# A change to a kernel

A Trainium2 kernel in raw Bass. Each change is traced through the code before it is run; then its result is given, and at the end why.

## The inputs

The reference program's inputs, by name, type and shape:

~~~text
x: float32 [3125, 32]
src: int32 [100000]
dst: int32 [100000]
edge_attr_2: float32 [100000, 2]
edge_attr_3: float32 [100000, 3]
edge_weight: float32 [100000]
node_vec1: float32 [3125, 1]
L0_gnn_w1: float32 [1, 64]
L0_gnn_b1: float32 [64]
L0_gnn_w2: float32 [64, 384]
L0_gnn_b2: float32 [384]
L1_gnn_stn1_w: float32 [125, 1, 64]
L1_gnn_stn1_b: float32 [64]
L1_gnn_stn2_w: float32 [125, 64, 64]
L1_gnn_stn2_b: float32 [64]
L1_gnn_stn3_w: float32 [64, 64]
L1_gnn_stn3_b: float32 [64]
L1_gnn_stn4_w: float32 [64, 3]
L1_gnn_stn4_b: float32 [3]
L1_gnn_conv_w: float32 [125, 32, 32]
L1_gnn_conv_b: float32 [32]
L2_gnn_weight: float32 [9, 32, 32]
L2_gnn_root_w: float32 [32, 32]
L2_gnn_root_b: float32 [32]
L3_gnn_W: float32 [32, 32]
L3_gnn_b: float32 [32]
~~~

## The kernel

This version passes the check below. Parts that the changes do not touch are left out, as marked.

~~~python
from contextlib import ExitStack
from math import pi, sqrt
import concourse.bass as bass
from concourse import mybir
F32 = mybir.dt.float32
BF16 = mybir.dt.bfloat16
FP16 = mybir.dt.float16
I32 = mybir.dt.int32
ALU = mybir.AluOpType
ACT = mybir.ActivationFunctionType
AX = mybir.AxisListType
P = 125
N = 3125
E = 100000
T = E // P
NT = N // P
C = 32
GMAX = 8
QW = 782
HW = QW // 2
NP4 = 4 * QW
KN = 125
KR = 100
LB = 100
# ... lines 25 to 35 left out
def build(nc, A, out):
    with ExitStack() as ctx:
        def sb(name, shape, dt=F32):
            return ctx.enter_context(nc.sbuf_tensor(name, shape, dt))
        def sem(name):
            return ctx.enter_context(nc.semaphore(name))
        def dram(name, shape, dt=F32):
            return nc.dram_tensor(name, shape, dt, kind="Internal").ap()
        h0_tab = dram("h0_tab", (N, C + 3))
        z2_tab = dram("z2_tab", (N * KN, 64))
        z3_tab = dram("z3_tab", (N * KR, 64))
        t_tab = dram("t_tab", (N, 3))
        zl2_tab = dram("zl2_tab", (N, 288))
        y3_tab = dram("y3_tab", (N, 34))
        s1_tab = [dram(f"s1_tab{k}", (N + P, 65)) for k in range(8)]
        X = sb("X", [P, NT, C])
        H = sb("H", [P, NT, C])
        srcf = sb("srcf", [P, T])
        dstf = sb("dstf", [P, T])
        src_q, src_r = sb("src_q", [P, T]), sb("src_r", [P, T])
        dst_q, dst_r = sb("dst_q", [P, T]), sb("dst_r", [P, T])
        idx2 = sb("idx2", [P, T, 2], I32)
        idxk = sb("idxk", [P, T], I32)
        idx1s = sb("idx1s", [P, T], I32)
        idx1d = sb("idx1d", [P, T], I32)
        att3 = sb("att3", [P, T, 3])
        basis = sb("basis", [P, T * 9])
        unit = basis[:, 0:T * 5].rearrange("p (t k) -> p t k", k=5)
        basis8 = basis[:, 0:T * 8].rearrange("p (t k) -> p t k", k=8)
        basis9 = basis[:, :].rearrange("p (t k) -> p t k", k=9)
        ident = sb("ident", [128, 128])
        iota_h = sb("iota_h", [P, QW], FP16)
        quads = sb("quads", [P, GMAX, 4, C])
        zeros = sb("zeros", [P, 392], BF16)
# ... lines 70 to 76 stand in the diff
        WORK = 23600
        work = sb("work", [128, WORK])
        ps = ctx.enter_context(nc.psum_tensor("ps", [128, 8, 512], F32))
        at = [0]
        def carve(parts, shape, dt=F32):
            n = 1
            for d in shape:
                n *= d
            words = n if dt in (F32, I32) else (n + 1) // 2
            a = work[0:parts, at[0]:at[0] + words]
            at[0] += words
            assert at[0] <= WORK, at[0]
            if dt != F32:
                a = a.bitcast(dt)
            if len(shape) > 1:
                names = "abcde"[:len(shape)]
                a = a.rearrange("p (%s) -> p %s" % (" ".join(names), " ".join(names)),
                                **{k: d for k, d in zip(names, shape)})
            return a
        def bc(ap, shape):
            return ap.broadcast_to(shape)
        at[0] = 0
        stage_i = carve(LB, [2, NB, P], I32)
        iota_i = carve(P, [QW], I32)
        quads_i = carve(P, [4, C], I32)
# ... lines 102 to 104 left out
        with nc.Block() as block:
            s = {k: sem("set_" + k) for k in ("load", "index", "const", "zero", "zeroed", "float", "turned", "copied", "quad", "step", "unit")}
            @block.sync
            def _(sp):
                for k, a in enumerate(("src", "dst")):
                    sp.dma_start(stage_i[:, k], A[a].rearrange("(b r p) -> r b p", r=LB, p=P)).then_inc(s["index"], 16)
                sp.dma_start(stage3, A["edge_attr_3"].rearrange("(b r p) c -> r b (p c)", r=LB, p=P)).then_inc(s["load"], 16)
                sp.dma_start(X[:, :, :], A["x"].rearrange("(j p) c -> p j c", p=P)).then_inc(s["load"], 16)
                for k, a in enumerate(("L1_gnn_stn1_b", "L1_gnn_stn2_b", "L1_gnn_stn3_b")):
                    sp.dma_start(wbias[:, k:k + 1], A[a].rearrange("(n a) -> n a", a=1)).then_inc(s["load"], 16)
                sp.wait_ge(s["load"], 80)
# ... lines 116 to 120 left out
            def _(gp):
                gp.iota(iota_i, [[1, QW]], base=0, channel_multiplier=0).then_inc(s["const"], 1)
                gp.iota(quads_i, [[1, 4], [0, C]], base=0, channel_multiplier=0).then_inc(s["const"], 1)
# ... lines 124 to 128 left out
            def _(pe):
                pe.wait_ge(s["const"], 4)
                pe.wait_ge(s["float"], 1)
                for k in range(5):
                    if k == 2:
                        pe.wait_ge(s["load"], 80)
                    if k >= 4:
                        pe.wait_ge(s["copied"], k - 3)
                    for b in range(NB):
                        src = stage_f[:, k, b, :] if k < 2 else stage3[:, b, k - 2::3]
                        mm = pe.transpose(ps[0:P, 2 * (k % 4) + b // 4, (b % 4) * LB:(b % 4 + 1) * LB], src, ident[0:LB, 0:LB])
                    mm.then_inc(s["turned"], 1)
            @block.vector
            def _(v):
# ... lines 143 to 147 left out
                v.tensor_copy(quads[:, :, :, :], bc(quads_i[:, None], [P, GMAX, 4, C]))
                v.memset(zeros[:, :], 0.0)
                for k in range(5):
                    v.wait_ge(s["turned"], k + 1)
                    src = ps[0:P, 2 * (k % 4):2 * (k % 4) + 2, 0:4 * LB]
# ... lines 153 to 156 left out
                for f, q, r, i in ((srcf, src_q, src_r, idx1s), (dstf, dst_q, dst_r, idx1d)):
# ... lines 158 to 166 left out
        norm_steps, norm_root = sem("norm_steps"), sem("norm_root")
        def layer_norm(layer):
            s, r, n = norm_steps, norm_root, 9 * layer
            sq = carve(P, [NT, C])
            def vec(v):
                v.tensor_reduce(st1[:, :], X[:, :, :], AX.X, ALU.add).then_inc(s, 1)
                v.wait_ge(s, n + 1)
                v.tensor_scalar(st2[:, :], st1[:, :], 1.0 / C, None, ALU.mult).then_inc(s, 1)
                v.wait_ge(s, n + 2)
                v.tensor_tensor(H[:, :, :], X[:, :, :], bc(st2[:, :, None], [P, NT, C]), ALU.subtract).then_inc(s, 1)
# ... lines 177 to 179 left out
                v.tensor_reduce(st1[:, :], sq, AX.X, ALU.add).then_inc(s, 1)
                v.wait_ge(s, n + 5)
                v.tensor_scalar(st1[:, :], st1[:, :], 1.0 / C, 1e-5, ALU.mult, ALU.add).then_inc(s, 1)
# ... lines 183 to 185 left out
                v.tensor_tensor(H[:, :, :], H[:, :, :], bc(st3[:, :, None], [P, NT, C]), ALU.mult).then_inc(s, 1)
# ... lines 187 to 218 left out
        def two_step(eng, pairs, first, second, lead):
            if first is None:
# ... lines 221 to 224 left out
            first(0, 0)
            if lead == 2:
                first(1, 0)
            with eng.Fori(0, pairs - 1) as i:
                first(*((1, i) if lead == 1 else (0, i + 1)))
                second(0, i)
                first(*((0, i + 1) if lead == 1 else (1, i + 1)))
                second(1, i)
            if lead == 1:
                first(1, pairs - 1)
            second(0, pairs - 1)
            second(1, pairs - 1)
        edge_sems = {k: sem("edge_" + k) for k in ["window", "products", "squared", "onehot"] + [
            f"{k}{x}" for k in ("message", "high", "residual", "middle", "low", "quads", "ready", "scattered",
                                "hidden", "radial", "radial_used") for x in (0, 1)]}
# ... lines 240 to 242 left out
        def edge_phase(name, G, on_act, gathers, F, extra, quad, rest, more):
            at[0] = keep
            PAIRS = T // G // 2
            U = F // 32
            FM = F + (2 if extra == "pair" else 0)
            NPASS = 3 * U + (1 if extra == "pair" else 0)
            s = dict(edge_sems)
            rows, wins = {}, {}
            for key, table, idx, ng, run in gathers:
                rows[key] = carve(P, [2, G * ng, run])
                wins[key] = carve(P, [2, G * ng], I32)
                for x in range(2):
                    s[f"{key}{x}"] = sem(f"{name}_{key}{x}")
# ... lines 256 to 265 left out
            with nc.Block() as block:
                @block.gpsimd
                def _(gp):
                    def gather(x, i):
                        for key, table, idx, ng, run in gathers:
# ... lines 271 to 274 left out
                        for key, table, idx, ng, run in gathers:
                            for k in range(G * ng):
                                gp.indirect_dma_start(rows[key][:, x, k, :], None, table, bass.IndirectOffsetOnAxis(
# ... lines 278 to 285 left out
                def _(v):
                    if "v_begin" in env:
                        env["v_begin"](v)
                    if extra == "pair":
                        v.memset(stat[:, :, 3 * U, :, :], 0.0)
                    by_quad = lambda a: a.rearrange("p g (q c) -> p g q c", c=C)
                    def split(x, i):
                        g = 2 * i + x
                        v.wait_ge(s[f"scattered{x}"], i + 1)
                        v.tensor_tensor(by_quad(ohq[:, x]), quads[:, 0:G], bc(quad[:, bass.ds(g * G, G)][:, :, None, None], [P, G, 4, C]),
# ... lines 296 to 301 left out
                        def spread(k, last=False):
                            for u in range(U):
                                o = v.tensor_tensor(by_quad(stat[:, x, 3 * u + k]), by_quad(ohq[:, x]),
                                                    bc(part[:, x, k, :, None, 32 * u:32 * u + 32], [P, G, 4, C]), ALU.mult)
                            if extra == "pair":
# ... lines 307 to 318 left out
                def _(a):
# ... lines 320 to 331 left out
                    def middle(x, i):
                        a.wait_ge(s[f"residual{x}"], i + 1)
                        a.activation(part[:, x, 1], res, ACT.Copy).then_inc(s[f"middle{x}"], 1)
                    first = env.get("a_first", lambda a, x, i: None)
                    first(a, 0, 0)
                    first(a, 1, 0)
                    high(0, 0)
# ... lines 339 to 347 stand in the diff
                    onehots(1, PAIRS - 1)
                    middle(1, PAIRS - 1)
                @block.tensor
                def _(pe):
                    def scatter(x, i):
                        pe.wait_ge(s[f"ready{x}"], i + 1)
                        for k in range(G):
                            jobs = [(p // 3, stat[:, x, p, k, :]) for p in range(3 * U)]
                            if extra == "pair":
                                jobs.append((U, stat[:, x, 3 * U, k, :]))
                            if extra == "ones":
                                jobs.append((U, ohq[:, x, k, :]))
                            for u, w in jobs:
                                for h in range(2):
                                    mm = pe.matmul(ps[:, 2 * u + h, 0:HW], w, ohr[:, x, k, h * HW:(h + 1) * HW],
                                                   start=False, stop=False, skip_group_check=True)
                        mm.then_inc(s[f"scattered{x}"], 1)
                    for b in range(2 * nacc):
                        mm = pe.matmul(ps[:, b, 0:HW], zeros[:, 0:128], zeros[:, 0:HW], start=True, stop=False, skip_group_check=True)
                        if b < 2:
                            mm.then_inc(s[f"scattered{b}"], 1)
                    first = env.get("pe_first")
                    two_step(pe, PAIRS, first and (lambda x, i: first(pe, x, i)), scatter, 2)
                    for b in range(2 * nacc):
                        pe.matmul(ps[:, b, 0:HW], zeros[:, 0:128], zeros[:, 0:HW], start=False, stop=True, skip_group_check=True)
# ... lines 373 to 376 left out
        def unit_to_rows(eng, bank, dst, row):
            for q in range(4):
                for h in range(2):
                    c0 = q * QW + h * HW
                    o = eng(dst[row:row + 32, c0:c0 + HW], ps[32 * q:32 * q + 32, bank + h, 0:HW])
            return o
        def turn_to_nodes(pe, table, bank):
            for j in range(NT):
                mm = pe.transpose(ps[0:P, bank + j // 16, (j % 16) * 32:(j % 16) * 32 + 32], table[0:32, j * P:(j + 1) * P],
                                  ident[0:32, 0:32])
            return mm
        def nodes_of(bank):
            return ps[0:P, bank:bank + 2, :].rearrange("p b (j c) -> p (b j) c", c=32)[:, 0:NT, :]
        def turn_to_features(pe, nodes):
            for j in range(NT):
                mm = pe.transpose(ps[0:32, j // 4, (j % 4) * P:(j % 4 + 1) * P], nodes[:, j, :], ident[0:P, 0:P])
            return mm
        def copy_features(v, dst):
            v.tensor_copy(dst[0:32, 0:24 * P].rearrange("p (b n) -> p b n", b=6), ps[0:32, 0:6, 0:4 * P])
            return v.tensor_copy(dst[0:32, 24 * P:N], ps[0:32, 6, 0:P])
        at[0] = 0
# ... lines 398 to 400 left out
        after_hats = at[0]
# ... lines 402 to 405 left out
        at[0] = T * 9
        spline_tmp = (carve(P, [T, 3]), corner, frac, carve(P, [T, 2, 2]), carve(P, [T]))
        with nc.Block() as block:
            weights_done = sem("spline1")
            consts_done = sem("spline1_consts")
# ... lines 411 to 436 left out
        at[0] = 0
# ... lines 438 to 442 left out
        assert at[0] <= T * 9
        at[0] = after_hats + P + 2 + T
        turned = carve(P, [2, D1, P])
# ... lines 446 to 450 left out
        with nc.Block() as block:
            s = {f"{k}{x}": sem(f"c1_{k}{x}") for k in ("src_row", "ready", "step", "turned", "copied", "summed", "rows", "index") for x in range(2)}
            s["weight"], s["one"], s["window"] = sem("c1_weight"), sem("c1_one"), sem("c1_window")
            added = [sem(f"c1_added{k}") for k in range(D1)]
# ... lines 455 to 467 left out
            def _(v):
                def group(x, i, first=False):
# ... lines 470 to 472 left out
                    if not first:
# ... lines 474 to 484 left out
                    v.tensor_reduce(first_rank[:, x], ranked, AX.X, ALU.max).then_inc(s[f"step{x}"], 1)
# ... lines 486 to 497 left out
            def _(pe):
                def turn(x, i):
                    pe.wait_ge(s[f"ready{x}"], i + 1)
                    for k in range(D1):
                        mm = pe.matmul(ps[0:KN, 2 * x + k // 4, (k % 4) * P:(k % 4 + 1) * P], bask[:, x, k, :], eq[:, x, k, :],
                                       start=True, stop=True, skip_group_check=True)
                    mm.then_inc(s[f"turned{x}"], 1)
                def multiply(x, i):
                    pe.wait_ge(s[f"copied{x}"], i + 1)
                    pe.wait_ge(s[f"rows{x}"], i + 1)
                    for k in range(D1):
                        pe.matmul(ps[0:P, 4 + x, 64 * k:64 * k + 64], turned[:, x, k, :], w1, start=True, stop=True, skip_group_check=True)
                        mm = pe.matmul(ps[0:P, 6 + x, k:k + 1], eq[:, x, k, :], one, start=True, stop=True, skip_group_check=True)
                    mm.then_inc(s[f"summed{x}"], 1)
                pe.wait_ge(s["weight"], 16)
                pe.wait_ge(s["one"], 1)
                for x in range(2):
                    pe.sem_inc(s[f"rows{x}"], 1)
                two_step(pe, PAIRS1, turn, multiply, 1)
            @block.scalar
            def _(a):
                def copy_turned(x, i):
                    a.wait_ge(s[f"turned{x}"], i + 1)
                    for h in range(2):
                        o = a.activation(turned[:, x, 4 * h:4 * h + 4, :], ps[0:KN, 2 * x + h, 0:4 * P].rearrange("p (g e) -> p g e", g=4), ACT.Copy)
                    o.then_inc(s[f"copied{x}"], 1)
                def rows(x, i, first=False):
                    a.wait_ge(s[f"summed{x}"], i + 1)
                    if not first:
                        for k in range(D1):
                            a.wait_ge(added[k], 32 * i + (16 * x - 16))
                    a.activation(sums[:, x, :, 64], ps[0:P, 6 + x, 0:D1], ACT.Copy)
                    a.activation(sums[:, x, :, 0:64], ps[0:P, 4 + x, :].rearrange("p (g f) -> p g f", g=D1), ACT.Copy).then_inc(s[f"rows{x}"], 1)
# ... lines 531 to 544 left out
            def _(gp):
                def add(x, i, first=False):
# ... lines 547 to 552 left out
                    for k in range(D1):
                        if not first:
                            gp.wait_ge(added[k], 32 * i + 16 * x)
                            gp.nop(nofuse=True)
                        gp.indirect_dma_start(s1_tab[k], bass.IndirectOffsetOnAxis(ap=win1[:, x, k:k + 1], axis=0), sums[:, x, k, :], None,
                                              compute_op=ALU.add).then_inc(added[k], 16)
# ... lines 559 to 563 left out
                for k in range(D1):
                    gp.wait_ge(added[k], 16 * (T // D1))
        def spline_conv(env):
# ... lines 567 to 569 left out
            def message(v, env, x, i):
# ... lines 571 to 585 left out
                v.tensor_reduce(msg[:, x], prod.rearrange("p g k f -> p g f k"), AX.X, ALU.add).then_inc(s[f"message{x}"], 1)
            env["message"] = message
        def elu(s, table, rows, bias):
            low = carve(rows, [NP4])
            def sca(a, start):
                a.wait_ge(s, start)
                a.activation(table[0:rows, :], table[0:rows, :], ACT.Identity, bias=bias).then_inc(s, 1)
                a.wait_ge(s, start + 2)
                a.activation(low, low, ACT.Exp).then_inc(s, 1)
            def vec(v, start):
                v.wait_ge(s, start + 1)
                v.tensor_scalar(low, table[0:rows, :], 0.0, None, ALU.min).then_inc(s, 1)
                v.wait_ge(s, start + 3)
                v.tensor_scalar(table[0:rows, :], table[0:rows, :], 0.0, None, ALU.max).then_inc(s, 1)
                v.wait_ge(s, start + 4)
                v.scalar_tensor_tensor(table[0:rows, :], low, -1.0, table[0:rows, :], ALU.add, ALU.add).then_inc(s, 1)
            return sca, vec
        at[0] = 0
# ... lines 604 to 607 left out
        at[0] = 0
        with nc.Block() as block:
            s = {k: sem("n1_" + k) for k in ("load", "sum", "mean", "turned", "copied", "elu")}
            elu_a, elu_v = elu(s["elu"], nodeT, 64, wbias[:, 0:1])
            @block.sync
            def _(sp):
                for k in range(D1):
                    sp.dma_start(parts[:, k], s1_tab[k][0:N, :].rearrange("(j p) c -> p j c", p=P)).then_inc(s["load"], 16)
                sp.wait_ge(s["load"], 16 * D1)
            @block.vector
            def _(v):
                n = [0]
                def done(ins):
                    ins.then_inc(s["sum"], 1)
                    n[0] += 1
                    v.wait_ge(s["sum"], n[0])
                v.wait_ge(s["load"], 16 * D1)
# ... lines 625 to 631 left out
                v.wait_ge(s["turned"], 1)
                v.tensor_copy(nodeT[0:64, 0:24 * P].rearrange("p (b n) -> p b n", b=6), ps[0:64, 0:6, 0:4 * P])
                v.tensor_copy(nodeT[0:64, 24 * P:N], ps[0:64, 6, 0:P])
                v.memset(nodeT[0:64, N:NP4], 0.0).then_inc(s["copied"], 1)
                v.tensor_scalar(mean, bc(rdeg[:, :, None], [P, NT, 64]), 1.0, None, ALU.mult).then_inc(s["mean"], 1)
                v.wait_ge(s["turned"], 2)
                v.tensor_copy(rdegT[0:64, 0:24 * P].rearrange("p (b n) -> p b n", b=6), ps[0:64, 0:6, 0:4 * P])
                v.tensor_copy(rdegT[0:64, 24 * P:N], ps[0:64, 6, 0:P])
                v.memset(rdegT[0:64, N:NP4], 1.0).then_inc(s["copied"], 1)
                v.wait_ge(s["copied"], 2)
                v.sem_inc(s["elu"], 1)
                elu_v(v, 1)
            @block.tensor
            def _(pe):
                for k in range(2):
# ... lines 647 to 649 left out
                    for j in range(NT):
                        mm = pe.transpose(ps[0:64, j // 4, (j % 4) * P:(j % 4 + 1) * P], mean[:, j, :], ident[0:P, 0:P])
                    mm.then_inc(s["turned"], 1)
# ... lines 653 to 655 left out
        table_sems = {k: sem("table_" + k) for k in ("product", "out_a", "out_v", "high", "residual", "middle", "low", "placed_a",
                                               "placed_v")}
        def table_block(name, F, weight, z_tab, paired, more_v=None):
# ... lines 659 to 661 left out
            half = [3 * (len(cuts) - 1), per]
            KH = 50 if paired else 75
            W = 2 * F if paired else F
            BANKS = 5
# ... lines 666 to 673 left out
            at[0] = 0
            wst = carve(128, [len(stacks), KN * F], BF16)
            hp_at = at[0]
            hst = carve(128, [len(passes), NP4], BF16)
            zst_at = at[0]
            zst = carve(P, [100 if paired else KN, W])
            at[0] = zst_at
            wraw = carve(F, [KN * F])
            at[0] = zst_at
            h_res, h_part = carve(F, [NP4]), carve(F, [3, NP4], BF16)
            at[0] = hp_at
# ... lines 685 to 691 left out
            with nc.Block() as block:
                s = dict(table_sems, **{k: sem(name + "_" + k) for k in ("weight", "stored0", "stored1")})
                outs = ("out_a", "out_v")
                @block.sync
                def _(sp):
                    sp.dma_start(wraw.rearrange("i (k o) -> i k o", k=KN), weight.rearrange("k i o -> i k o")).then_inc(s["weight"], 16)
                    with sp.Fori(0, NT) as j:
                        for h in range(2):
                            for e in range(2):
                                sp.wait_ge(s[outs[e]], j * (per // 2) + (3 + (half[h] + 1 - e) // 2))
                            sp.nop(nofuse=True)
                            rows = slice(0, KH) if h == 0 else slice(KH, zst.shape[1])
                            for first, many in ((0, 112), (112, P - 112)):
                                sp.dma_start(z[bass.ds(j * P + first, many), rows, :], zst[first:first + many, rows, :]
                                             ).then_inc(s[f"stored{h}"], 16)
                    for h in range(2):
                        sp.wait_ge(s[f"stored{h}"], 32 * NT)
                @block.tensor
                def _(pe):
                    for e in outs:
                        pe.sem_inc(s[e], 3)
# ... lines 713 to 715 left out
                    with pe.Fori(0, NT) as j:
                        for c, (k0, a, b) in enumerate(chunks):
                            pe.wait_ge(s[outs[(c - BANKS) % 2]], j * (per // 2) + ((c - BANKS) // 2 + 4))
                            for n, p in enumerate(passes):
                                K = len(p) * F
                                mm = pe.matmul(ps[0:P, c % BANKS, 0:(b - a) * F], hst[0:K, n, bass.ds(j * P, P)],
                                               wst[0:K, side[n], (25 * k0 + a) * F:(25 * k0 + b) * F],
                                               start=n == 0, stop=n == len(passes) - 1, skip_group_check=True)
                            mm.then_inc(s["product"], 1)
                def copy_out(eng, copy, e, j, first):
                    free = 0
                    for c, (k0, a, b) in enumerate(chunks):
                        if c % 2 != e:
                            continue
                        while not first and free < 2 and k0 >= (0, 2 if paired else 3)[free]:
                            eng.wait_ge(s[f"stored{free}"], 32 * j)
                            free += 1
                        eng.wait_ge(s["product"], j * per + (c + 1))
                        src = ps[0:P, c % BANKS, 0:(b - a) * F].rearrange("p (k f) -> p k f", f=F)
# ... lines 735 to 783 left out
        edge_phase("e2", 4, 2, (("z", z2_tab, idx2[:, :, :].rearrange("p t k -> p (t k)"), 2, 7 * 64),), 64, None, src_q, src_r, spline_conv)
        at[0] = 0
        w3, w4, h3 = carve(64, [64]), carve(65, [3]), carve(65, [NP4])
        with nc.Block() as block:
            s = {k: sem("n2_" + k) for k in ("load", "sum0", "sum1", "elu", "h3", "product", "ones", "t", "tn", "stored")}
# ... lines 789 to 791 left out
            def _(sp):
# ... lines 793 to 795 left out
                sp.dma_start(w3, A["L1_gnn_stn3_w"]).then_inc(s["load"], 16)
                sp.dma_start(w4[0:64, :], A["L1_gnn_stn4_w"]).then_inc(s["load"], 16)
                sp.dma_start(w4[64:65, :], A["L1_gnn_stn4_b"].rearrange("(a n) -> a n", a=1)).then_inc(s["load"], 16)
                sp.wait_ge(s["tn"], 1)
                sp.dma_start(t_tab.rearrange("(j p) c -> p j c", p=P), tn[:, :, :]).then_inc(s["stored"], 16)
                sp.wait_ge(s["stored"], 16)
            @block.scalar
            def _(a):
                unit_to_rows(lambda o, i: a.activation(o, i, ACT.Copy), 0, nodeT, 0).then_inc(s["sum0"], 1)
                elu_a(a, 1)
                a.wait_ge(s["product"], 1)
                a.activation(h3[0:64, :].rearrange("p (b n) -> p b n", b=8), ps[0:64, :, 0:HW], ACT.Copy).then_inc(s["h3"], 1)
                elu3_a(a, 1)
            @block.tensor
            def _(pe):
                pe.wait_ge(s["load"], 48)
                pe.wait_ge(s["elu"], 6)
                for b in range(8):
                    mm = pe.matmul(ps[0:64, b, 0:HW], w3, nodeT[0:64, b * HW:(b + 1) * HW], start=True, stop=True)
                mm.then_inc(s["product"], 1)
                pe.wait_ge(s["ones"], 1)
                pe.wait_ge(s["h3"], 6)
                for j in range(NT):
                    mm = pe.matmul(ps[0:P, 0, 3 * j:3 * j + 3], h3[:, j * P:(j + 1) * P], w4, start=True, stop=True)
                mm.then_inc(s["t"], 1)
            @block.vector
            def _(v):
                v.memset(h3[64:65, :], 1.0).then_inc(s["ones"], 1)
                unit_to_rows(lambda o, i: v.tensor_copy(o, i), 2, nodeT, 32).then_inc(s["sum1"], 1)
                v.wait_ge(s["sum0"], 1)
                v.wait_ge(s["sum1"], 1)
                v.tensor_tensor(nodeT[0:64, :], nodeT[0:64, :], rdegT[:, :], ALU.mult).then_inc(s["elu"], 1)
                elu_v(v, 1)
                elu3_v(v, 1)
                v.wait_ge(s["t"], 1)
                v.tensor_copy(tn[:, :, :], ps[0:P, 0, 0:3 * NT].rearrange("p (j c) -> p j c", c=3)).then_inc(s["tn"], 1)
# ... lines 832 to 838 stand in the diff
        w2all = carve(65, [384])
        norm2, square = carve(P, [T]), carve(P, [T])
        with nc.Block() as block:
            vec_norm, sca_norm = layer_norm(0)
            s = {k: sem("l0_" + k) for k in ("weights", "unit", "root", "store", "mix")}
            @block.sync
            def _(sp):
# ... lines 846 to 850 left out
                sp.dma_start(h0_tab[:, 0:C].rearrange("(j p) c -> p j c", p=P), H[:, :, :]).then_inc(s["store"], 16)
                sp.dma_start(h0_tab[:, C:C + 3].rearrange("(j p) c -> p j c", p=P), tn[:, :, :]).then_inc(s["store"], 16)
                sp.wait_ge(s["store"], 32)
            @block.scalar
            def _(a):
                sca_norm(a)
                a.wait_ge(s["unit"], 5)
                a.activation(square, norm2, ACT.Sqrt).then_inc(s["root"], 1)
            @block.vector
            def _(v):
                vec_norm(v)
                v.memset(hid[64:65, :, :], 1.0)
# ... lines 863 to 871 left out
                v.wait_ge(s["root"], 1)
# ... lines 873 to 879 left out
                m1 = w2mix[:, 0:256].rearrange("h (r u x w) -> h r u x w", r=2, u=8, x=2)
                m2 = w2mix[:, 256:384].rearrange("h (r u w) -> h r u w", r=2, u=8)
                v.tensor_scalar(m1[:, 0, :, 0, :], w01[:, 0], PATH_00, None, ALU.mult)
                v.tensor_scalar(m1[:, 0, :, 1, :], w01[:, 1], PATH_01, None, ALU.mult)
                v.tensor_scalar(m1[:, 1, :, 0, :], w01[:, 2], PATH_10, None, ALU.mult)
                v.tensor_scalar(m1[:, 1, :, 1, :], w11[:, :, :, 2], PATH_11_2, None, ALU.mult)
                v.tensor_scalar(m2[:, 1], w11[:, :, :, 1], PATH_11_1, None, ALU.mult)
                v.tensor_scalar(m2[:, 0], w11[:, :, :, 2], -PATH_11_2 / 3.0, None, ALU.mult).then_inc(s["mix"], 1)
                v.wait_ge(s["mix"], 1)
                v.scalar_tensor_tensor(m2[:, 0], w11[:, :, :, 0], PATH_11_0, m2[:, 0], ALU.mult, ALU.add)
        def layer0(env):
# ... lines 891 to 901 stand in the diff
            def sp_prog(sp):
                for x in range(2):
                    sp.dma_start(wrow[:, x, :], we[:, x * G * P:(x + 1) * G * P].broadcast_to([64, G * P])
                                 ).then_inc(s[f"weight_row{x}"], 16)
                with sp.Fori(1, PAIRS) as i:
                    for x in range(2):
                        sp.wait_ge(s[f"hidden{x}"], i)
                        sp.nop(nofuse=True)
                        sp.dma_start(wrow[:, x, :], we[:, bass.ds((2 * i + x) * (G * P), G * P)].broadcast_to([64, G * P])
# ... lines 911 to 930 stand in the diff
                n = [0]
                per = 7
                def done(ins):
                    ins.then_inc(s["products"], 1)
                    n[0] += 1
                    v.wait_ge(s["products"], g * per + n[0])
                rows = env["rows"]["h"][:, x]
                f1 = rows[:, :, 8:32].rearrange("p g (w o) -> p g w o", o=3)
                r = unit[:, bass.ds(g * G, G), :]
                v.wait_ge(s[f"h{x}"], 16 * G * i + 16 * G)
# ... lines 941 to 960 stand in the diff
                hu = red[:, :, 40:64].rearrange("p g (u o) -> p g u o", o=3)
                qu = red[:, :, 8:16]
                v.tensor_copy(env["msg"][:, x, :, 0:8], red[:, :, 0:8])
                v.tensor_copy(hx[:, :, :, 0:3], hu)
                v.tensor_tensor(c3, bc(qu[:, :, :, None], [P, G, 8, 3]), bc(r[:, :, None, 0:3], [P, G, 8, 3]), ALU.mult)
                done(v.tensor_copy(hx[:, :, :, 3:5], hu[:, :, :, 0:2]))
                v.tensor_tensor(c1, bc(r[:, :, None, 1:4], [P, G, 8, 3]), hx[:, :, :, 2:5], ALU.mult)
                done(v.tensor_tensor(c2, bc(r[:, :, None, 2:5], [P, G, 8, 3]), hx[:, :, :, 1:4], ALU.mult))
                v.tensor_tensor(c3, c3, gu, ALU.add)
                done(v.tensor_tensor(c1, c1, c2, ALU.subtract))
                a3 = att3[:, bass.ds(g * G, G), :]
                v.wait_ge(s[f"t{x}"], 16 * G * i + 16 * G)
                done(v.tensor_tensor(a3, a3, env["rows"]["t"][:, x], ALU.add))
                v.tensor_tensor(a3, a3, rows[:, :, 32:35], ALU.subtract)
                v.tensor_tensor(env["msg"][:, x, :, 8:32].rearrange("p g (u o) -> p g u o", o=3), c1, c3, ALU.add
# ... lines 976 to 989 stand in the diff
            @block.scalar
            def _(a):
                unit_to_rows(lambda o, i: a.activation(o, i, ACT.Copy), 0, nodeT, 0).then_inc(s["sum"], 1)
                sca_norm(a)
            @block.tensor
# ... lines 995 to 1011 stand in the diff
                spline_weights(v, s["spline"], 1, att3[:, :, :], True, spline_tmp)
                v.wait_ge(s["features"], 1)
                copy_features(v, nodeT)
        table_block("z3", 32, A["L1_gnn_conv_w"], z3_tab, True)
        keep = 0
        edge_phase("e3", 8, 4, (("z", z3_tab, idxk[:, :], 1, 7 * 64),), 32, None, src_q, src_r, spline_conv)
        at[0] = 0
        cb = carve(P, [C])
        wl2 = carve(33, [320])
        zl = carve(P, [NT, 288])
        root = carve(P, [NT, C])
# ... lines 1023 to 1025 left out
        with nc.Block() as block:
            vec_norm, sca_norm = layer_norm(2)
            s = {k: sem("n4_" + k) for k in ("load", "sum", "mean", "turned", "added", "features", "product", "copied",
                                              "stored", "att", "att_in", "hat")}
            @block.sync
            def _(sp):
                zero_edge_sems(sp)
                sp.dma_start(stage2, A["edge_attr_2"].rearrange("(b r p) c -> r b (p c)", r=LB, p=P)).then_inc(s["load"], 16)
                sp.dma_start(cb, A["L1_gnn_conv_b"].rearrange("(a n) -> a n", a=1).broadcast_to([P, C])).then_inc(s["load"], 16)
                sp.dma_start(wl2[0:32, 0:288].rearrange("i (k o) -> i k o", k=9), A["L2_gnn_weight"].rearrange("k i o -> i k o")
                             ).then_inc(s["load"], 16)
                sp.dma_start(wl2[0:32, 288:320], A["L2_gnn_root_w"]).then_inc(s["load"], 16)
                sp.dma_start(wl2[32:33, 288:320], A["L2_gnn_root_b"].rearrange("(a n) -> a n", a=1)).then_inc(s["load"], 16)
                sp.wait_ge(s["copied"], NT)
                sp.dma_start(zl2_tab.rearrange("(j p) c -> p j c", p=P), zl).then_inc(s["stored"], 16)
                sp.wait_ge(s["stored"], 16)
            @block.scalar
            def _(a):
                unit_to_rows(lambda o, i: a.activation(o, i, ACT.Copy), 0, nodeT, 0).then_inc(s["sum"], 1)
                sca_norm(a)
            @block.tensor
            def _(pe):
                pe.wait_ge(s["mean"], 1)
                turn_to_nodes(pe, nodeT, 4).then_inc(s["turned"], 1)
                pe.wait_ge(norm_steps, 27)
                turn_to_features(pe, H).then_inc(s["turned"], 1)
                pe.wait_ge(s["features"], 1)
                pe.wait_ge(s["load"], 80)
                for j in range(NT):
                    if j >= 8:
                        pe.wait_ge(s["copied"], j - 7)
                    pe.matmul(ps[0:P, j % 8, 0:320], nodeT[0:33, j * P:(j + 1) * P], wl2, start=True, stop=True).then_inc(s["product"], 1)
                pe.wait_ge(s["copied"], NT)
                for k in range(2):
                    for b in range(NB):
                        mm = pe.transpose(ps[0:P, 2 * k + b // 4, (b % 4) * LB:(b % 4 + 1) * LB], stage2[:, b, k::2], ident[0:LB, 0:LB])
                    mm.then_inc(s["att"], 1)
            @block.vector
            def _(v):
                v.wait_ge(s["sum"], 1)
                v.tensor_tensor(nodeT[0:32, :], nodeT[0:32, :], rdegT[0:32, :], ALU.mult).then_inc(s["mean"], 1)
                v.wait_ge(s["load"], 80)
                v.tensor_tensor(X[:, :, :], X[:, :, :], bc(cb[:, None, :], [P, NT, C]), ALU.add).then_inc(s["added"], 1)
                v.wait_ge(s["added"], 1)
                v.wait_ge(s["turned"], 1)
                v.tensor_tensor(X[:, :, :], X[:, :, :], nodes_of(4), ALU.add).then_inc(s["added"], 1)
                v.wait_ge(s["added"], 2)
# ... lines 1073 to 1075 left out
                v.wait_ge(s["turned"], 2)
                copy_features(v, nodeT).then_inc(s["features"], 1)
                for j in range(NT):
                    v.wait_ge(s["product"], j + 1)
                    v.tensor_copy(root[:, j, :], ps[0:P, j % 8, 288:320])
                    v.tensor_copy(zl[:, j, :], ps[0:P, j % 8, 0:288]).then_inc(s["copied"], 1)
                for k in range(2):
                    v.wait_ge(s["att"], k + 1)
                    v.tensor_copy(att2[:, :, k].rearrange("p (a b) -> p a b", a=2), ps[0:P, 2 * k:2 * k + 2, 0:4 * LB]).then_inc(s["att_in"], 1)
# ... lines 1085 to 1099 left out
                v.tensor_copy(H[:, :, :], root)
        def nine_kernels(env):
            msg, s, G, rows = env["msg"], env["s"], env["G"], env["rows"]["z"]
            prods = carve(P, [2, G * 9, C])
            def message(v, env, x, i):
                g = 2 * i + x
                weights = basis9[:, bass.ds(g * G, G), :].rearrange("p g k -> p (g k)")
                prod = prods[:, x]
                v.wait_ge(s[f"z{x}"], 16 * G * i + 16 * G)
                v.tensor_tensor(prod, rows[:, x].rearrange("p g (k f) -> p (g k) f", k=9), bc(weights[:, :, None], [P, G * 9, C]),
                                ALU.mult).then_inc(s["products"], 1)
                v.wait_ge(s["products"], g + 1)
# ... lines 1112 to 1125 stand in the diff
                sp.dma_start(mask, A["node_vec1"]).then_inc(s["load"], 16)
                sp.wait_ge(s["table"], 1)
                sp.dma_start(y3_tab.rearrange("(j p) c -> p j c", p=P), y3).then_inc(s["stored"], 16)
                sp.wait_ge(s["stored"], 16)
            @block.scalar
            def _(a):
                unit_to_rows(lambda o, i: a.activation(o, i, ACT.Copy), 0, nodeT, 0).then_inc(s["sum"], 1)
                a.wait_ge(s["dis"], 1)
                a.activation(dis_m, dis, ACT.Sqrt).then_inc(s["root"], 1)
                sca_norm(a)
            @block.tensor
# ... lines 1137 to 1146 stand in the diff
                v.wait_ge(s["root"], 1)
                v.reciprocal(dis, dis_m).then_inc(s["dis"], 1)
                v.wait_ge(s["dis"], 2)
                v.scalar_tensor_tensor(dis, deg_s[:, :], 0.0, dis, ALU.is_gt, ALU.mult).then_inc(s["dis"], 1)
                v.wait_ge(s["dis"], 3)
                v.wait_ge(s["load"], 16)
                v.tensor_tensor(dis_m, dis, mask, ALU.mult).then_inc(s["dis"], 1)
                v.wait_ge(s["rd"], 2)
                v.wait_ge(s["turned"], 1)
                v.tensor_tensor(H[:, :, :], nodes_of(4), bc(rd[:, :, None], [P, NT, C]), ALU.mult).then_inc(s["added"], 1)
                v.wait_ge(s["added"], 2)
                v.tensor_tensor(X[:, :, :], X[:, :, :], H[:, :, :], ALU.add).then_inc(s["added"], 1)
                v.wait_ge(s["added"], 3)
# ... lines 1160 to 1162 left out
                v.tensor_scalar(H[:, :, :], H[:, :, :], -big, big, ALU.max, ALU.min).then_inc(s["guard"], 1)
                v.wait_ge(s["guard"], 1)
                v.wait_ge(s["dis"], 4)
                v.tensor_copy(y3[:, :, 32], dis)
                v.tensor_copy(y3[:, :, 33], dis_m)
                v.tensor_tensor(y3[:, :, 0:32], H[:, :, :], bc(dis_m[:, :, None], [P, NT, C]), ALU.mult).then_inc(s["table"], 1)
        def plain(env):
            G = env["G"]
# ... lines 1171 to 1174 left out
        edge_phase("e5", 8, 3, (("y", y3_tab, idx1d[:, :], 1, 34),), 32, "pair", src_q, src_r, plain)
        at[0] = 0
        dis2, dis_2, num, den, zero = (carve(P, [NT]) for _ in range(5))
        wl3, b3 = carve(32, [C]), carve(P, [C])
        res = carve(P, [NT, C])
        with nc.Block() as block:
            s = {k: sem("n6_" + k) for k in ("load", "sum", "pair", "turned", "step", "root", "ratio", "features", "product",
                                              "out", "stored")}
            @block.sync
            def _(sp):
                sp.dma_start(wl3, A["L3_gnn_W"]).then_inc(s["load"], 16)
                sp.dma_start(b3, A["L3_gnn_b"].rearrange("(a n) -> a n", a=1).broadcast_to([P, C])).then_inc(s["load"], 16)
                sp.wait_ge(s["out"], 3)
                sp.dma_start(out.rearrange("(j p) c -> p j c", p=P), X[:, :, :]).then_inc(s["stored"], 16)
                sp.wait_ge(s["stored"], 16)
            @block.scalar
            def _(a):
                unit_to_rows(lambda o, i: a.activation(o, i, ACT.Copy), 0, nodeT, 0).then_inc(s["sum"], 1)
                a.wait_ge(s["step"], 1)
                a.activation(dis_2, dis2, ACT.Sqrt).then_inc(s["root"], 1)
            @block.tensor
            def _(pe):
                pe.wait_ge(s["sum"], 1)
                turn_to_nodes(pe, nodeT, 4).then_inc(s["turned"], 1)
                pe.wait_ge(s["pair"], 1)
                turn_to_nodes(pe, rdegT, 6).then_inc(s["turned"], 1)
                pe.wait_ge(s["ratio"], 1)
                turn_to_features(pe, H).then_inc(s["turned"], 1)
                pe.wait_ge(s["features"], 1)
                pe.wait_ge(s["load"], 32)
                for j in range(NT):
                    mm = pe.matmul(ps[0:P, j // 16, (j % 16) * 32:(j % 16) * 32 + 32], nodeT[0:32, j * P:(j + 1) * P], wl3,
                                   start=True, stop=True)
                mm.then_inc(s["product"], 1)
            @block.vector
            def _(v):
# ... lines 1211 to 1215 left out
                unit_to_rows(lambda o, i: v.tensor_copy(o, i), 2, rdegT, 0).then_inc(s["pair"], 1)
                done(v.tensor_scalar(dis2, deg_s[:, :], 1.0, None, ALU.max))
                v.wait_ge(s["root"], 1)
                done(v.reciprocal(dis2, dis_2))
                done(v.scalar_tensor_tensor(dis2, deg_s[:, :], 0.0, dis2, ALU.is_gt, ALU.mult))
                v.wait_ge(s["turned"], 2)
                pair = nodes_of(6)
                done(v.tensor_reduce(num, pair[:, :, 0:6:2], AX.X, ALU.add))
                done(v.tensor_reduce(den, pair[:, :, 1:6:2], AX.X, ALU.add))
# ... lines 1225 to 1229 left out
                done(v.tensor_tensor(H[:, :, :], nodes_of(4), bc(dis2[:, :, None], [P, NT, C]), ALU.mult))
                done(v.tensor_tensor(H[:, :, :], H[:, :, :], bc(num[:, :, None], [P, NT, C]), ALU.mult))
                done(v.tensor_tensor(H[:, :, :], H[:, :, :], bc(den[:, :, None], [P, NT, C]), ALU.mult))
                done(v.tensor_scalar(zero, zero, -1.0, 1.0, ALU.mult, ALU.add))
                v.tensor_tensor(H[:, :, :], H[:, :, :], bc(zero[:, :, None], [P, NT, C]), ALU.mult).then_inc(s["ratio"], 1)
                v.wait_ge(s["turned"], 3)
                copy_features(v, nodeT).then_inc(s["features"], 1)
                v.wait_ge(s["load"], 32)
                v.tensor_tensor(X[:, :, :], X[:, :, :], bc(b3[:, None, :], [P, NT, C]), ALU.add).then_inc(s["out"], 1)
                v.wait_ge(s["product"], 1)
                v.wait_ge(s["out"], 1)
                v.tensor_tensor(X[:, :, :], X[:, :, :], nodes_of(0), ALU.add).then_inc(s["out"], 2)
# ... lines 1242 to 1245 left out
def kernel(**inputs):
# ... lines 1247 to 1261 left out
    out = nc.dram_tensor("out_0", (N, C), _mybir.dt.float32, kind="ExternalOutput").ap()
# ... lines 1263 to 1265 left out
~~~

## The check

Each version is built for the chip and then run in the instruction-level simulator with its race detector on. The run must end, and the outputs must be finite and agree with the reference within bounds. A version can fail by a data race, a semaphore race, a deadlock, NaN or inf, wrong values, a read of memory that it has not written, or a refusal by the build. The simulator fills memory that was never written with NaN and refuses most reads of bytes that still belong to an earlier tile. The race detector takes semaphore waits and drains, with what follows from them, as order. Queue order serves between TensorE's matmuls and transposes, except in the row-tile case below; on another engine it does not order a compute instruction's write after an earlier compute instruction's read, whatever the distance. It also counts as data races, when nothing orders them, two engines on one PSUM bank and 32-partition quadrant, reads included; two matmuls from different row tiles of one tiling mode into one bank and quadrant; and two Pool instructions in which different Q7 cores both read or both write the same 16 partitions, the cores being counted from each operand's start partition. A wait on an engine's compute instruction covers its earlier compute instructions. Most reads of SBUF or PSUM bytes last written under another tensor's name are refused, padding included.

## Change 1, to the kernel above

~~~diff
--- before.py
+++ after.py
@@ -70,7 +70,6 @@
         nodeT = sb("nodeT", [65, NP4])
         rdegT = sb("rdegT", [64, NP4])
         deg_s = sb("deg_s", [P, NT])
-        deg_d = sb("deg_d", [P, NT])
         tn = sb("tn", [P, NT, 3])
         st1, st2, st3 = sb("st1", [P, NT]), sb("st2", [P, NT]), sb("st3", [P, NT])
         wbias = sb("wbias", [64, 4])
@@ -339,9 +338,9 @@
                     onehots(0, 0)
                     with a.Fori(0, PAIRS - 1) as i:
                         for x, y, j in ((0, 1, i), (1, 0, i + 1)):
+                            first(a, x, i + 1)
                             middle(x, i)
                             high(y, j)
-                            first(a, x, i + 1)
                             onehots(y, j)
                     middle(0, PAIRS - 1)
                     high(1, PAIRS - 1)
@@ -832,7 +831,7 @@
         at[0] = 0
         w2mix = carve(65, [384])
         w1c = carve(64, [2])
-        G0 = 4
+        G0 = 8
         hid = carve(65, [2, G0 * P])
         wrow = carve(64, [2, G0 * P])
         keep = at[0]
@@ -891,11 +890,14 @@
             s, name, G, PAIRS = env["s"], env["name"], env["G"], env["PAIRS"]
             x16 = carve(P, [G, 16])
             dots = carve(P, [G, 8, 3])
+            prod1_at = at[0]
             prod1 = carve(P, [G, 16, 16])
             prod2 = carve(P, [G, 16, 3, 8])
             red = carve(P, [G, 64])
+            end, at[0] = at[0], prod1_at
             hx = carve(P, [G, 8, 5])
             c1, c2, c3 = carve(P, [G, 8, 3]), carve(P, [G, 8, 3]), carve(P, [G, 8, 3])
+            at[0] = end
             for x in range(2):
                 s[f"weight_row{x}"] = sem(f"weight_row{x}")
             we = A["edge_weight"].rearrange("(a n) -> a n", a=1)
@@ -911,20 +913,20 @@
                                      ).then_inc(s[f"weight_row{x}"], 16)
             def hidden(a, x, i):
                 a.wait_ge(s[f"weight_row{x}"], 16 * i + 16)
-                a.wait_ge(s[f"radial{x}"], 2 * i + 2)
+                a.wait_ge(s[f"radial{x}"], (G // 2) * i + G // 2)
                 a.activation(hid[0:64, x, :], wrow[:, x, :], ACT.Relu, bias=w1c[:, 1:2], scale=w1c[:, 0:1]
                              ).then_inc(s[f"hidden{x}"], 1)
             def radial(pe, x, i):
                 pe.wait_ge(s[f"hidden{x}"], i + 1)
-                for half in range(2):
-                    pe.wait_ge(s[f"radial_used{half}"], 2 * i + (x + 1))
-                    for k in (2 * half, 2 * half + 1):
-                        mm = pe.matmul(ps[0:P, 4 + k, 0:384], hid[:, x, k * P:(k + 1) * P], w2mix, start=True, stop=True,
+                for pair in range(G // 2):
+                    pe.wait_ge(s[f"radial_used{pair % 2}"], (2 * i + x) * (G // 4) + (pair // 2 + 1))
+                    for k in (2 * pair, 2 * pair + 1):
+                        mm = pe.matmul(ps[0:P, 4 + k % 4, 0:384], hid[:, x, k * P:(k + 1) * P], w2mix, start=True, stop=True,
                                        skip_group_check=True)
                     mm.then_inc(s[f"radial{x}"], 1)
             def v_begin(v):
                 for x in range(2):
-                    v.sem_inc(s[f"radial{x}"], 2)
+                    v.sem_inc(s[f"radial{x}"], G // 2)
                     v.sem_inc(s[f"radial_used{x}"], 1)
             def message(v, env, x, i):
                 g = 2 * i + x
@@ -941,20 +943,21 @@
                 v.tensor_copy(x16[:, :, 0:8], rows[:, :, 0:8])
                 done(v.tensor_tensor(dots, f1, bc(r[:, :, None, 0:3], [P, G, 8, 3]), ALU.mult))
                 done(v.tensor_reduce(x16[:, :, 8:16], dots, AX.X, ALU.add))
-                for half in range(2):
-                    t2 = slice(2 * half, 2 * half + 2)
-                    v.wait_ge(s[f"radial{x}"], 2 * i + (3 + half))
-                    rad = ps[0:P, 4 + 2 * half:6 + 2 * half, :]
+                for pair in range(G // 2):
+                    t2 = slice(2 * pair, 2 * pair + 2)
+                    v.wait_ge(s[f"radial{x}"], (G // 2) * i + (G // 2 + pair + 1))
+                    bank = 4 + 2 * (pair % 2)
+                    rad = ps[0:P, bank:bank + 2, :]
                     v.tensor_tensor(prod1[:, t2], rad[:, :, 0:256].rearrange("p t (r c) -> p t r c", c=16),
                                     bc(x16[:, t2, None, :], [P, 2, 16, 16]), ALU.mult)
                     for t in range(2):
-                        k = 2 * half + t
+                        k = 2 * pair + t
                         o = v.tensor_tensor(prod2[:, k], bc(rad[:, t, 256:384].rearrange("p (r c) -> p r c", c=8)[:, :, None, :],
                                                             [P, 16, 3, 8]),
                                             bc(f1[:, k].rearrange("p w o -> p o w")[:, None, :, :], [P, 16, 3, 8]), ALU.mult)
-                    o.then_inc(s[f"radial_used{half}"], 1)
+                    o.then_inc(s[f"radial_used{pair % 2}"], 1)
                 for half in range(2):
-                    v.wait_ge(s[f"radial_used{half}"], g + 2)
+                    v.wait_ge(s[f"radial_used{half}"], g * (G // 4) + (G // 4 + 1))
                 v.tensor_reduce(red[:, :, 0:16], prod1, AX.X, ALU.add)
                 done(v.tensor_reduce(red[:, :, 16:64], prod2.rearrange("p g r o w -> p g (r o) w"), AX.X, ALU.add))
                 gu = red[:, :, 16:40].rearrange("p g (u o) -> p g u o", o=3)
@@ -976,14 +979,13 @@
                                 ).then_inc(s[f"message{x}"], 1)
                 assert n[0] == per
             env.update(sp=sp_prog, a_first=hidden, v_begin=v_begin, pe_first=radial, message=message)
-        edge_phase("e0", G0, 3, (("h", h0_tab, idx1s[:, :], 1, C + 3), ("t", t_tab, idx1d[:, :], 1, 3)),
-                   32, "ones", dst_q, dst_r, layer0)
+        edge_phase("e0", G0, 6, (("h", h0_tab, idx1s[:, :], 1, C + 3), ("t", t_tab, idx1d[:, :], 1, 3)),
+                   32, None, dst_q, dst_r, layer0)
         at[0] = 0
         spline_tmp = (carve(P, [T, 3]), carve(P, [T, 3]), carve(P, [T, 3, 2]), carve(P, [T, 2, 2]), carve(P, [T]))
-        degT = carve(32, [NP4])
         with nc.Block() as block:
             vec_norm, sca_norm = layer_norm(1)
-            s = {k: sem("n0_" + k) for k in ("sum", "deg", "turned", "features", "spline")}
+            s = {k: sem("n0_" + k) for k in ("sum", "turned", "features", "spline")}
             @block.sync
             def _(sp):
                 zero_edge_sems(sp)
@@ -995,17 +997,13 @@
             def _(pe):
                 pe.wait_ge(s["sum"], 1)
                 turn_to_nodes(pe, nodeT, 4).then_inc(s["turned"], 1)
-                pe.wait_ge(s["deg"], 1)
-                turn_to_nodes(pe, degT, 6).then_inc(s["turned"], 1)
                 pe.wait_ge(norm_steps, 18)
                 turn_to_features(pe, H).then_inc(s["features"], 1)
             @block.vector
             def _(v):
-                unit_to_rows(lambda o, i: v.tensor_copy(o, i), 2, degT, 0).then_inc(s["deg"], 1)
+                v.wait_ge(s["turned"], 1)
+                v.tensor_tensor(X[:, :, :], X[:, :, :], nodes_of(4), ALU.add).then_inc(s["turned"], 1)
                 v.wait_ge(s["turned"], 2)
-                v.tensor_copy(deg_d[:, :], nodes_of(6)[:, :, 0])
-                v.tensor_tensor(X[:, :, :], X[:, :, :], nodes_of(4), ALU.add).then_inc(s["turned"], 1)
-                v.wait_ge(s["turned"], 3)
                 vec_norm(v)
                 v.tensor_scalar(att3[:, :, :], att3[:, :, :], 0.0, 1.0, ALU.max, ALU.min).then_inc(s["spline"], 1)
                 v.wait_ge(s["spline"], 1)
@@ -1112,14 +1110,15 @@
                 v.tensor_reduce(msg[:, x], prod.rearrange("p (g k) f -> p g f k", k=9), AX.X, ALU.add).then_inc(s[f"message{x}"], 1)
             env["message"] = message
         keep = 0
-        edge_phase("e4", 8, 5, (("z", zl2_tab, idx1s[:, :], 1, 288),), 32, None, dst_q, dst_r, nine_kernels)
+        edge_phase("e4", 8, 5, (("z", zl2_tab, idx1s[:, :], 1, 288),), 32, "ones", dst_q, dst_r, nine_kernels)
         at[0] = 0
         mask = carve(P, [NT])
         dis, dis_m, rd = carve(P, [NT]), carve(P, [NT]), carve(P, [NT])
         y3 = carve(P, [NT, 34])
+        degT = carve(32, [NP4])
         with nc.Block() as block:
             vec_norm, sca_norm = layer_norm(3)
-            s = {k: sem("n5_" + k) for k in ("load", "sum", "turned", "rd", "root", "dis", "added", "guard", "table", "stored")}
+            s = {k: sem("n5_" + k) for k in ("load", "sum", "deg", "turned", "rd", "root", "dis", "added", "guard", "table", "stored")}
             @block.sync
             def _(sp):
                 zero_edge_sems(sp)
@@ -1137,10 +1136,14 @@
             def _(pe):
                 pe.wait_ge(s["sum"], 1)
                 turn_to_nodes(pe, nodeT, 4).then_inc(s["turned"], 1)
+                pe.wait_ge(s["deg"], 1)
+                turn_to_nodes(pe, degT, 6).then_inc(s["turned"], 1)
             @block.vector
             def _(v):
                 v.tensor_scalar(dis, deg_s[:, :], 1.0, None, ALU.max).then_inc(s["dis"], 1)
-                v.tensor_scalar(rd, deg_d[:, :], 1.0, None, ALU.max).then_inc(s["rd"], 1)
+                unit_to_rows(lambda o, i: v.tensor_copy(o, i), 2, degT, 0).then_inc(s["deg"], 1)
+                v.wait_ge(s["turned"], 2)
+                v.tensor_scalar(rd, nodes_of(6)[:, :, 0], 1.0, None, ALU.max).then_inc(s["rd"], 1)
                 v.tensor_tensor(X[:, :, :], X[:, :, :], H[:, :, :], ALU.add).then_inc(s["added"], 1)
                 v.wait_ge(s["rd"], 1)
                 v.reciprocal(rd, rd).then_inc(s["rd"], 1)
~~~

### Trace

1. The hunks in order.
 - `deg_d` goes.
 - In `edge_phase`, ACT issues `first(a, x, i + 1)` before `middle(x, i)`.
 - `G0` goes from 4 to 8, so `hid` and `wrow` double.
 - In `layer0`, `hx, c1, c2, c3` now lie over `prod1`.
 - `hidden`, `radial`, `v_begin` and `message` count pairs (four per group) on PSUM banks 4-7, with `radial*` and `radial_used*` recounted.
 - e0 has 6 one-hots on ACT and `extra` None.
 - n0 drops `degT`, `deg` and one `turned` step.
 - e4 takes `"ones"`.
 - n5 gains `degT`, semaphore `deg` and a second transpose into banks 6-7.

2. Counts of `radial_used`. `v_begin` gives each 1. PE `radial(0,0)`: pairs 0 and 1 wait for 1; pair 2 waits for `0*2 + 2` = 2 on used0, which `message(0,0)` pair 0 gives; pair 3 likewise on used1. `radial(1,0)` pair 0 waits for 1*2+1 = 3, given by pair 2 of `message(0,0)`. For g = 99 (x=1, i=49) pair 3 waits for 200, and the supply is 1 + 99*2 + 1 = 200. The closing V wait is 2g+3, equal to 1+2g+2. Exact throughout.

3. Counts of `radial`. Seed 4. `message(x,i)` pair p waits for 4i+5+p, which only matmul pair p of trip i supplies. `hidden(x,i)` waits for 4i+4, meaning all four pairs of trip i-1, so PE has finished with `hid[:, x]`. At i=0 the seed alone meets it, since PE itself still waits on `hidden`. No other increment can satisfy these waits early.

4. Banks. `4 + k % 4` with k = 2,3 hits banks 6,7, matching V's `bank = 4 + 2*(pair % 2)`. The rewrite of 4,5 by pair 2 comes after the increment on the last `prod2` product of pair 0, and a wait on it covers the earlier `prod1` product. PE writing one pair while V reads the other is on different banks. Scatter holds banks 0 and 1 (U=1). No collision.

5. Does PE's new dependence on the same group's message deadlock? PE runs `radial(0,i+1)` before `scatter(0,i)`, and cannot finish it until V has entered `message(0,i+1)`. V's loop is among the left-out lines; ACT's printed order, and the old ACT order (where `middle(0,0)` preceded `hidden(0,1)`), fit message(0,0), then message(1,i), split(0,i), message(0,i+1), split(1,i).
 Under that: split(0,0) and split(1,0) wait on PE only for the zeroing increments. message(0,1) feeds radial(0,1), then PE runs scatter(0,0), then radial(1,1), which message(1,1) drains; split(0,1) needs scatter(0,0), already passed. message(0,2) needs PE past scatter(1,0), whose ready comes from split(1,0), before message(1,1) on V. A middle trip repeats this, and the last has no further radial. It advances.

6. ACT in the same loop: `first(0, i+1)` needs radial(0,i) whole, hence message(0,i) through its second pair. `high(0,i)` stands earlier on ACT and, judging from the message/high chain, already follows message(0,i). `first(1,i+1)` comes after `high(1,i)` in the same way. `middle(0,i)` is then held up only by a `weight_row` DMA, and that DMA waits on `hidden0 >= i+1`, already issued. The last trip calls first with 49, which `Fori(1, PAIRS)` supplies.

7. Overlay on `prod1`: 320 + 3*192 = 896 words inside 2048. Does the write of `hx` overtake the reduce of `prod1`? The reduce of `prod2` after it is wrapped in `done(...)`, whose wait covers both. Does the next message's `prod1` product overwrite `c1` or `c3` while the final add reads them? That add has no V wait of its own, but the next message's `done(v.tensor_tensor(dots, ...))` waits on a later V instruction and covers it. `hx` columns 0:3 and 3:5 are both written before being read. The order of steps within `c1, c2, c3` is as printed, seven `done` calls, `per = 7`.

8. Space for e0 in 4-byte words. Kept: 384+2+2000+2000 = 4386. Rows and windows: 560+16+48+16 = 640. Operands whose carves are left out, sized from their use: msg 512, stat 3072, ohr 6256, ohq 1024, part 768, res 256, together 11888. Layer: 128+192+2048+3072+512 = 5952. Sum 22866 against 23600, so 734 words (2936 bytes) remain. Without the overlay it would be 23762, which accounts for the overlay's purpose. The unseen carves could add something, but nothing printed shows it.

9. Data slices: T=800 gives PAIRS=50; the gather waits 16*8*i+128 match eight DMAs per table. `we` is cut at (2i+x)*1000. `hid` row 64 is memset across both halves at the new width. `radial` output is 384 fp32, within one bank.

10. n0: PE gives `turned` 1, V waits for it, adds X, gives 2 and waits for 2. The features transposes into banks 0-6 wait on `norm_steps` 18, after V's read of bank 4, and on `sum` for ACT's reads. Removed waits served only `degT`.

11. e4 with `"ones"`: `nine_kernels` uses no PSUM, and both phases use `dst_q, dst_r`, so the degree is the same count. `nacc` is computed on a left-out line; its loop zeroes the banks, as it did for e0's "ones". ohq is read by PE after `ready`, in a scatter whose increment guards reuse.

12. n5: V copies banks 2,3 while ACT copies 0,1; PE writes 4,5 after `sum`, then 6,7 after `deg`. V's read `nodes_of(6)[:, :, 0]` waits for `turned` 2, an fp32 PSUM read, legal for VectorE. `degT` has all 32 rows and 3128 columns written before the transposes. PE needs ACT's `sum`, and ACT needs `dis` 1 only afterwards, which V increments first, so no cycle. `rd` counts stay 1, 2. The printed uses of `deg_d` are all replaced.

13. Weighing: no fault is found. The riskiest new access is the `prod1`/`c1` overlay, closed by the `dots` `done` wait; the next is PE blocking inside `radial`, which advances given V's lead-one order. Residual doubt lies in the 734-word margin and the unseen lines. The forecast is a pass.

Verdict before the run: it passes the check (chance of passing: 82 in 100).

### Result

The version passed the check.

## Why change 1 passed

A near version failed with a data race:

~~~text
RaceCondition: Single-core race (core 0)
WRITE(work) without proper synchronization with prior op READ(work) which is DVE instruction #4318, but this WRITE is only synchronized with DVE instructions through #4316.
Prior Instruction I-2537 : DVE TensorTensor out=[dt.float32@work_set+5034:[[23600, 125], [32, 8], [1, 24]]] in=[dt.float32@work_set+17433:[[23600, 125], [1, 192]], dt.float32@work_set+18137:[[23600, 125], [1, 192]]] op=AluOpType.add  update:S[edge_message0]++1
[cut]
~~~

From that version to this one:

~~~diff
--- before.py
+++ after.py
@@ -895,8 +895,7 @@
             prod2 = carve(P, [G, 16, 3, 8])
             red = carve(P, [G, 64])
-            c1 = dots
             end, at[0] = at[0], prod1_at
             hx = carve(P, [G, 8, 5])
-            c2, c3 = carve(P, [G, 8, 3]), carve(P, [G, 8, 3])
+            c1, c2, c3 = carve(P, [G, 8, 3]), carve(P, [G, 8, 3]), carve(P, [G, 8, 3])
             at[0] = end
             for x in range(2):
~~~

The tightest place is the reuse of scratch between messages. The closing add of `message` reads `c1` and `c3` and signals only `message{x}`; `message` itself has no later wait on it. Here `hx, c1, c2, c3` lie over `prod1`, and the next message writes `prod1` only after `done(v.tensor_tensor(dots, ...))`. That wait is on a later Vector instruction, so it covers the add. `dots` is written ahead of that wait, but its last reader is the reduce into `x16`, itself wrapped in `done`.

The near version had `c1 = dots`. Its message names the add reading offsets 17433 and 18137. With `dots` at 17433 (192 words), `prod1` starts at 17625, `hx` takes 320 words to 17945 and `c2` 192 to 18137, so the operands are `c1` (as `dots`) and `c3`. The write was ordered only through #4316, the add being #4318. The printed tail, `done` on `a3`, the `a3` subtract, then the add, fits those ids. The writer is cut off; of the printed Vector writes after the add, only the next message's `dots` product touches either operand ahead of the covering wait.

The deciding rule comes from the check and the message: Vector queue order does not order a write after an earlier read. Whether a chip would have corrupted the near version is not run.

The trace in hindsight. Step 7 decided it: it asked whether the next message overwrites `c1` or `c3` under the final add, and closed that with the `dots` wait. Step 8 is false: "Sum 22866 against 23600, so 734 words" should be 23257 and 343 words (1372 bytes), since 17433 puts the layer's start at 17305 and 17305 + 5952 = 23257. Its "23762" without the overlay should be 24153. Step 13 repeats the false 734-word margin. Its printed carves do reach 5026, matching the add's output at 5034. The 391 missing words lie on left-out lines. Step 5 rested on an inferred Vector loop order and step 11 on an unseen `nacc`; the pass shows that neither led to a fault in the simulator, not that the inferred order is the real one.

To carry over. When scratch is laid over another buffer of the same Vector routine, find the next trip's first write to those bytes and check that a wait covering the last read, or an explicit drain, comes before that write takes place, not after it.
